# Input tile `xa` made a ring of three, with its load moved to the head of the sync engine's step

A Trainium2 kernel in raw Bass, reviewed for correctness before it was run.

## The reference

~~~python
import numpy as np
import jax
import jax.numpy as jnp
def _softmax(x, axis=-1):
    return jax.nn.softmax(x, axis=axis)
def _gelu(x):
    return jax.nn.gelu(x, approximate=True)
def _silu(x):
    return jax.nn.silu(x)
def _sigmoid(x):
    return jax.nn.sigmoid(x)
def _layernorm(x, axis=-1, eps=1e-05):
    m = jnp.mean(x, axis=axis, keepdims=True)
    v = jnp.var(x, axis=axis, keepdims=True)
    return (x - m) / jnp.sqrt(v + eps)
def _scatter_add(tgt, idx, src, axis=0):
    return tgt.at[idx].add(src)
def _segment_sum(src, seg, n):
    return jax.ops.segment_sum(src, seg, n)
kernel_name = 'mk_seq_postln_d1_jaxref_r8_d03870'
def setup_inputs(seed: int=0):
    np.random.seed(seed)
    _w = jnp.asarray
    def _L0_attn_setup():
        import jax, jax.numpy as jnp
        import numpy as np
        import math
        D_MODEL = 128
        NUM_HEADS = 16
        HEAD = D_MODEL // NUM_HEADS
        EPS = 1e-05
        def _layernorm(x, w, b):
            mean = jnp.mean(x, axis=-1, keepdims=True)
            var = jnp.var(x, axis=-1, keepdims=True)
            return (x - mean) * w / jnp.sqrt(var + EPS) + b
        key = jax.random.key(seed)
        ks = jax.random.split(key, 5)
        x = jax.random.normal(ks[0], (2, 256, D_MODEL), dtype=jnp.float32)
        wq = jax.random.uniform(ks[1], (NUM_HEADS, D_MODEL, HEAD), dtype=jnp.float32) * 0.02
        wk = jax.random.uniform(ks[2], (NUM_HEADS, D_MODEL, HEAD), dtype=jnp.float32) * 0.02
        wv = jax.random.uniform(ks[3], (NUM_HEADS, D_MODEL, HEAD), dtype=jnp.float32) * 0.02
        wo = jax.random.uniform(ks[4], (D_MODEL, D_MODEL), dtype=jnp.float32) * 0.02
        ln_w = jnp.ones((D_MODEL,), dtype=jnp.float32)
        ln_b = jnp.zeros((D_MODEL,), dtype=jnp.float32)
        return {'x': x, 'ln_w': ln_w, 'ln_b': ln_b, 'wq': wq, 'wk': wk, 'wv': wv, 'wo': wo}
    _L0_attn_in = _L0_attn_setup()
    def _L0_ffn_setup():
        import jax, jax.numpy as jnp
        import numpy as np
        ALPHA = 1.0
        key = jax.random.key(seed)
        ks = jax.random.split(key, 7)
        B, S, IN, OUT = (8, 1024, 128, 128)
        RANK, DDIM, UDIM = (4, 100, 50)
        return {'hidden_states': jax.random.normal(ks[0], (B, S, IN), dtype=jnp.float32), 'W': jax.random.normal(ks[1], (OUT, IN), dtype=jnp.float32) * 0.02, 'b': jax.random.normal(ks[2], (OUT,), dtype=jnp.float32) * 0.02, 'lora_down': jax.random.normal(ks[3], (RANK, DDIM), dtype=jnp.float32) * 0.1, 'lora_up': jax.random.normal(ks[4], (UDIM, RANK), dtype=jnp.float32) * 0.1, 'down_aux': jax.random.normal(ks[5], (DDIM, IN), dtype=jnp.float32) * 0.03, 'up_aux': jax.random.normal(ks[6], (OUT, UDIM), dtype=jnp.float32) * 0.03}
    _L0_ffn_in = _L0_ffn_setup()
    _d = {'L0_attn_x': _L0_attn_in['x'], 'L0_attn_ln_w': _L0_attn_in['ln_w'], 'L0_attn_ln_b': _L0_attn_in['ln_b'], 'L0_attn_wq': _L0_attn_in['wq'], 'L0_attn_wk': _L0_attn_in['wk'], 'L0_attn_wv': _L0_attn_in['wv'], 'L0_attn_wo': _L0_attn_in['wo'], 'L0_ffn_W': _L0_ffn_in['W'], 'L0_ffn_b': _L0_ffn_in['b'], 'L0_ffn_lora_down': _L0_ffn_in['lora_down'], 'L0_ffn_lora_up': _L0_ffn_in['lora_up'], 'L0_ffn_down_aux': _L0_ffn_in['down_aux'], 'L0_ffn_up_aux': _L0_ffn_in['up_aux']}
    _x0 = _d['L0_attn_x']
    _d['L0_attn_x'] = jax.random.normal(jax.random.fold_in(jax.random.key(seed), 1), (32, 256, 128), dtype=_x0.dtype)
    del _x0
    return _d
def reference(L0_attn_x, L0_attn_ln_w, L0_attn_ln_b, L0_attn_wq, L0_attn_wk, L0_attn_wv, L0_attn_wo, L0_ffn_W, L0_ffn_b, L0_ffn_lora_down, L0_ffn_lora_up, L0_ffn_down_aux, L0_ffn_up_aux):
    def _L0_attn_ref(x, ln_w, ln_b, wq, wk, wv, wo):
        import jax, jax.numpy as jnp
        import numpy as np
        import math
        D_MODEL = 128
        NUM_HEADS = 16
        HEAD = D_MODEL // NUM_HEADS
        EPS = 1e-05
        def _layernorm(x, w, b):
            mean = jnp.mean(x, axis=-1, keepdims=True)
            var = jnp.var(x, axis=-1, keepdims=True)
            return (x - mean) * w / jnp.sqrt(var + EPS) + b
        y = _layernorm(x, ln_w, ln_b)
        seq_len = y.shape[-2]
        q = jnp.einsum('bsd,hde->bhse', y, wq)
        k = jnp.einsum('bsd,hde->bhse', y, wk)
        v = jnp.einsum('bsd,hde->bhse', y, wv)
        scores = jnp.einsum('bhse,bhte->bhst', q, k) / math.sqrt(HEAD)
        causal = jnp.triu(jnp.full((seq_len, seq_len), -jnp.inf, dtype=scores.dtype), k=1)
        scores = scores + causal
        weights = jax.nn.softmax(scores, axis=-1)
        attn = jnp.einsum('bhst,bhte->bshe', weights, v)
        attn = attn.reshape(*attn.shape[:-2], -1)
        out = attn @ wo
        return out + x
    def _L0_ffn_ref(hidden_states, W, b, lora_down, lora_up, down_aux, up_aux):
        import jax, jax.numpy as jnp
        import numpy as np
        ALPHA = 1.0
        lilora_weight = up_aux @ (lora_up @ (lora_down @ down_aux))
        base = jnp.einsum('bsi,oi->bso', hidden_states, W) + b
        delta = jnp.einsum('bsi,oi->bso', hidden_states, lilora_weight)
        return base + ALPHA * delta
    x = L0_attn_x
    x = _layernorm(x + _L0_attn_ref(x, L0_attn_ln_w, L0_attn_ln_b, L0_attn_wq, L0_attn_wk, L0_attn_wv, L0_attn_wo), axis=-1)
    x = _layernorm(x + _L0_ffn_ref(x, L0_ffn_W, L0_ffn_b, L0_ffn_lora_down, L0_ffn_lora_up, L0_ffn_down_aux, L0_ffn_up_aux), axis=-1)
    return x
_drawn_inputs = setup_inputs
def setup_inputs(seed=0):
    import zlib
    import numpy as np
    out = dict(_drawn_inputs(seed))
    spreads = {'L0_attn_ln_w': (1.0, 0.6), 'L0_attn_ln_b': (0.0, 0.8)}
    factors = {'L0_attn_wq': 8.0,
     'L0_attn_wk': 8.0,
     'L0_attn_wv': 8.0,
     'L0_attn_wo': 8.0,
     'L0_ffn_b': 8.553,
     'L0_ffn_lora_down': 3.965,
     'L0_ffn_lora_up': 4.372,
     'L0_ffn_down_aux': 3.672,
     'L0_ffn_up_aux': 4.074}
    for name, (base, spread) in spreads.items():
        noise = np.random.default_rng([zlib.crc32(name.encode()), seed]).standard_normal(out[name].shape)
        drawn = base * np.exp(spread * noise) if base else spread * noise
        out[name] = jnp.asarray(drawn.astype(out[name].dtype))
    for name, factor in factors.items():
        out[name] = (out[name] * factor).astype(out[name].dtype)
    return out
~~~

## The kernel before

This version passed the check below.

~~~python
from contextlib import ExitStack
import concourse.bass as bass
from concourse import mybir
F32 = mybir.dt.float32
BF16 = mybir.dt.bfloat16
ALU = mybir.AluOpType
ACT = mybir.ActivationFunctionType
P = 128
BATCHES, SEQ, D = 32, 256, 128
HEADS = 16
HD = D // HEADS
NB = SEQ // P
PARTS = 3
PART_ROWS = PARTS * HD
SPLIT_ROWS = PARTS * PART_ROWS
MAX_PARTS = 2
SCORE_ROWS = SPLIT_ROWS + MAX_PARTS
GROUP = 4
GROUPS = HEADS // GROUP
HALF = HEADS // 2
VW = P // GROUP
PW = SEQ + P
EPS = 1e-5
SCALE = float(HD) ** -0.5
LOWEST = -3.0e38
RING = 3
FIRST, LAST = -4, BATCHES + 2
LOOP_FROM = 4
LOOP_TO = LOOP_FROM + (BATCHES - 4 - LOOP_FROM) // RING * RING
RANK, DDIM, UDIM = 4, 100, 50
class Iteration:
    def __init__(self, eng, base, u, cache):
        self.eng, self.base, self.u, self.cache = eng, base, u, cache
        self.static = isinstance(base, int)
    def runs(self, offset):
        return not self.static or 0 <= self.base + self.u + offset < BATCHES
    def batch(self, offset):
        return self.base + (self.u + offset)
    def ring(self, offset):
        return ((self.base if self.static else LOOP_FROM) + self.u + offset) % RING
    def done(self, offset, per=1):
        c = self.u + offset + 1
        if self.static:
            return per * min(max(0, self.base + c), BATCHES)
        if (c, per) not in self.cache:
            self.cache[c, per] = self.eng.snap((self.base + c) * per if per > 1 else self.base + c)
        return self.cache[c, per]
def iterate(eng, step):
    for it in range(FIRST, LOOP_FROM):
        step(Iteration(eng, it, 0, {}))
    with eng.Fori(LOOP_FROM, LOOP_TO - RING + 1, RING) as base:
        cache = {}
        for u in range(RING):
            step(Iteration(eng, base, u, cache))
    for it in range(LOOP_TO, LAST + 1):
        step(Iteration(eng, it, 0, {}))
def build(nc, x, ln_w, ln_b, wq, wk, wv, wo, w_t, bias, down_t, up_t, down_aux, up_aux_t, out):
    with ExitStack() as ctx:
        def sb(name, shape, dt=F32):
            return ctx.enter_context(nc.sbuf_tensor(name, shape, dt))
        def sem(name):
            return ctx.enter_context(nc.semaphore(name))
        def sems(name, n):
            return [sem(f"{name}{i}") for i in range(n)]
        max_bank = [ctx.enter_context(nc.psum_tensor(f"max_bank{i}", [P, 512], F32)) for i in range(2)]
        score_bank = [ctx.enter_context(nc.psum_tensor(f"score_bank{i}", [P, 512], F32)) for i in range(2)]
        pv_bank = [ctx.enter_context(nc.psum_tensor(f"pv_bank{i}", [P, 512], F32)) for i in range(2)]
        bank6 = ctx.enter_context(nc.psum_tensor("bank6", [P, 512], F32))
        bank7 = ctx.enter_context(nc.psum_tensor("bank7", [P, 512], F32))
        ident = sb("ident", [P, P])
        ident_b = sb("ident_b", [P, P], BF16)
        causal = sb("causal", [P, SEQ])
        ones_row = sb("ones_row", [1, P])
        wq_s, wk_s, wv_s, wo_s = (sb(n, [P, D]) for n in ("wq_s", "wk_s", "wv_s", "wo_s"))
        wf_s = sb("wf_s", [P, D])
        w_raw = sb("w_raw", [P, D])
        lnw_s, lnb_s = sb("lnw_s", [P, 1]), sb("lnb_s", [P, 1])
        bias_row = sb("bias_row", [1, D])
        bias_s = sb("bias_s", [P, D])
        down_s, up_s = sb("down_s", [DDIM, RANK]), sb("up_s", [RANK, UDIM])
        daux_s, uaux_s = sb("daux_s", [DDIM, D]), sb("uaux_s", [UDIM, D])
        low1, low2 = sb("low1", [RANK, D]), sb("low2", [UDIM, D])
        zero_rows = sb("zero_rows", [MAX_PARTS * HEADS, SEQ], BF16)
        xa = sb("xa", [P, NB, D])
        power = sb("power", [P, NB])
        st1, mv1, ve1, rs1 = sb("st1", [P, NB, 6]), sb("mv1", [P, NB, 2]), sb("ve1", [P, NB]), sb("rs1", [P, NB])
        xhat = sb("xhat", [P, NB, D])
        yT = sb("yT", [P, SEQ])
        parts = sb("parts", [P, PARTS, 2, SEQ], BF16)
        rest = sb("rest", [P, 2, SEQ])
        v_ext = [sb(f"v_ext{i}", [P, NB, HEADS, VW]) for i in range(RING)]
        qx = [sb(f"qx{i}", [P, HEADS, SEQ], BF16) for i in range(RING)]
        kx = [sb(f"kx{i}", [P, HEADS, SEQ], BF16) for i in range(RING)]
        rowmax = [sb(f"rowmax{i}", [P, NB, HALF]) for i in range(2)]
        mpart = [sb(f"mpart{i}", [P, NB, MAX_PARTS, HALF], BF16) for i in range(2)]
        mT = [sb(f"mT{i}", [MAX_PARTS * HALF, SEQ], BF16) for i in range(2)]
        probs = sb("probs", [P, HEADS, 2 * SEQ])
        pv_s = [sb(f"pv_s{i}", [P, SEQ]) for i in range(2)]
        rden = [sb(f"rden{i}", [P, NB, GROUP]) for i in range(2)]
        attn = sb("attn", [P, NB, D])
        attnT = sb("attnT", [P, SEQ])
        xr = sb("xr", [P, NB, D])
        z = sb("z", [P, NB, D])
        st2, mv2, ve2, rs2 = sb("st2", [P, NB, 6]), sb("mv2", [P, NB, 2]), sb("ve2", [P, NB]), sb("rs2", [P, NB])
        nm2, nm3 = sb("nm2", [P, NB]), sb("nm3", [P, NB])
        x1 = sb("x1", [P, NB, D])
        x1b = sb("x1b", [P, NB, D])
        x1T = sb("x1T", [P, SEQ])
        f = sb("f", [P, NB, D])
        st3, mv3, ve3, rs3 = sb("st3", [P, NB, 6]), sb("mv3", [P, NB, 2]), sb("ve3", [P, NB]), sb("rs3", [P, NB])
        y = sb("y", [P, NB, D])
        q_rows = nc.dram_tensor("q_rows", [(PART_ROWS + MAX_PARTS) * HEADS, SEQ], BF16).ap()
        k_rows = nc.dram_tensor("k_rows", [(2 * PARTS - 1) * P, SEQ], BF16).ap()
        s_w = sem("weights_loaded")
        s_const = sem("constants_made")
        s_zero = sem("zero_rows_made_and_stored")
        s_const2 = sem("buffers_filled")
        s_low = sem("low_rank_product")
        s_lowc = sem("low_rank_copied")
        s_xa, s_xr, s_st = sem("xa_loaded"), sem("xr_loaded"), sem("y_stored")
        s_nm3 = sem("shift3")
        s_ve1, s_ve2, s_ve3 = (sem(f"variance_plus_eps{i}") for i in (1, 2, 3))
        s_stat1, s_mv1, s_rs1, s_xhat = sem("stats1"), sem("mean_var1"), sem("rstd1"), sem("xhat_ready")
        s_xT, s_yT = sem("xT_in_bank6"), sem("yT_ready")
        s_qk, s_p1, s_rest, s_p2, s_p3 = (sem("qk_in_bank6"), sem("parts1_ready"), sem("rest_ready"),
                                          sem("parts2_ready"), sem("parts3_ready"))
        s_q_stored = sem("q_stored")
        s_stored = sem("k_stored")
        s_expand = sem("heads_expanded")
        s_v, s_vx = sem("v_in_bank6"), sem("v_ext_ready")
        s_mscore, s_mread = sems("max_scores_in_bank_h", HEADS), sems("row_max_of_h", HEADS)
        s_mp1, s_mp2 = sems("max_part1_", 2), sems("max_part2_", 2)
        s_mTp, s_mT = sems("maxT_in_bank", 2), sems("maxT_ready", 2)
        s_mrow = sems("max_rows_loaded", 2)
        s_score, s_exp = sems("scores_in_bank_h", HEADS), sems("exp_of_h", HEADS)
        s_mask = sems("probs_masked_group", GROUPS)
        s_pv, s_pvs = sems("pv_in_bank_group", GROUPS), sems("pv_copied_group", GROUPS)
        s_ot, s_rden, s_norm = sems("pvT_in_bank_group", GROUPS), sems("rden_group", GROUPS), sems("attn_group", GROUPS)
        s_aT, s_aTs = sem("attnT_in_bank7"), sem("attnT_ready")
        s_wo, s_z = sem("out_in_bank7"), sem("z_ready")
        s_stat2, s_mv2, s_rs2, s_nm2, s_x1 = sem("stats2"), sem("mean_var2"), sem("rstd2"), sem("shift2"), sem("x1_ready")
        s_x1b, s_x1T, s_x1Ts = sem("x1_plus_bias"), sem("x1T_in_bank6"), sem("x1T_ready")
        s_ff, s_f = sem("linear_in_bank6"), sem("f_ready")
        s_stat3, s_mv3, s_rs3, s_y = sem("stats3"), sem("mean_var3"), sem("rstd3"), sem("y_ready")
        weights = [(wq_s, wq), (wk_s, wk), (wv_s, wv), (wo_s, wo), (w_raw, w_t), (lnw_s, ln_w), (lnb_s, ln_b),
                   (bias_row, bias), (down_s, down_t), (up_s, up_t), (daux_s, down_aux), (uaux_s, up_aux_t)]
        N_W = 16 * len(weights)
        N_CONST = 7
        EXPAND = 16 * 2 * PARTS
        STORES = 16 * 2
        MAX_ROWS = 16 * MAX_PARTS
        s_passed = {e: sem(f"waits_passed_{e}") for e in ("sp", "pool", "dve")}
        def alone(eng, name):
            eng.sem_inc(s_passed[name], 1)
        block = ctx.enter_context(nc.Block())
        def rows(dram, batch):
            return dram[bass.ds(batch, 1), :, :].rearrange("o (n p) d -> p (o n) d", p=P)
        @block.sync
        def _(sp):
            sp.dma_start(xa[:, :, :], rows(x, 0)).then_inc(s_xa, 16)
            for tile, dram in weights:
                sp.dma_start(tile[:, :], dram[:, :]).then_inc(s_w, 16)
            sp.wait_ge(s_zero, 1)
            sp.dma_start(q_rows[PARTS * P:, :], zero_rows[:, :]).then_inc(s_zero, 16)
            sp.wait_ge(s_zero, 17)
            sp.wait_ge(s_const2, 2)
            def store_parts(it):
                for dram, which, first, n, stored in ((q_rows, 0, 0, PARTS, s_q_stored), (k_rows, 1, 0, PARTS, s_stored),
                                                      (k_rows, 1, PARTS, PARTS - 1, s_stored)):
                    sp.dma_start(dram[first * P:(first + n) * P, :].rearrange("(i p) s -> p i s", p=P),
                                 parts[:, 0:n, which, :]).then_inc(stored, 16)
            def expand(it):
                r = it.ring(2)
                q, k = (t.rearrange("(r h) s -> r h s", h=HEADS) for t in (q_rows, k_rows))
                sp.wait_ge(s_q_stored, it.done(2, 16))
                for turn in range(PARTS):
                    a, n = turn * PART_ROWS, PART_ROWS + (MAX_PARTS if turn == PARTS - 1 else 0)
                    sp.dma_start(qx[r][a:a + n, :, :], q[0:n, :, :]).then_inc(s_expand, 16)
                sp.wait_ge(s_stored, it.done(2, STORES))
                for turn in range(PARTS):
                    a = turn * PART_ROWS
                    sp.dma_start(kx[r][a:a + PART_ROWS, :, :],
                                 k[turn * HD:turn * HD + PART_ROWS, :, :]).then_inc(s_expand, 16)
            def max_rows(it, half, offset):
                sp.wait_ge(s_mT[half], it.done(offset))
                for part in range(MAX_PARTS):
                    sp.dma_start(qx[it.ring(offset)][SPLIT_ROWS + part:SPLIT_ROWS + part + 1,
                                                     half * HALF:(half + 1) * HALF, :],
                                 mT[half][part * HALF:(part + 1) * HALF, :]).then_inc(s_mrow[half], 16)
            def step(it):
                if it.runs(0):
                    max_rows(it, 1, 0)
                if it.runs(2):
                    sp.wait_ge(s_expand, it.done(1, EXPAND))
                    alone(sp, "sp")
                    sp.wait_ge(s_p3, it.done(2))
                    store_parts(it)
                    sp.wait_ge(s_score[HEADS - 1], it.done(-1))
                    alone(sp, "sp")
                    expand(it)
                if it.runs(4) and it.runs(3):
                    sp.wait_ge(s_xhat, it.done(3))
                    sp.dma_start(xa[:, :, :], rows(x, it.batch(4))).then_inc(s_xa, 16)
                if it.runs(1):
                    max_rows(it, 0, 1)
                if it.runs(0):
                    sp.wait_ge(s_z, it.done(-1))
                    sp.dma_start(xr[:, :, :], rows(x, it.batch(0))).then_inc(s_xr, 16)
                if it.runs(-3):
                    sp.wait_ge(s_y, it.done(-3))
                    sp.dma_start(rows(out, it.batch(-3)), y[:, :, :]).then_inc(s_st, 16)
            iterate(sp, step)
            sp.wait_ge(s_st, 16 * BATCHES)
        @block.gpsimd
        def _(pool):
            for t in kx:
                ins = pool.memset(t[:, :, :], -1.0)
            ins.then_inc(s_const2, 1)
            pool.memset(ident[:, :], 0.0).then_inc(s_const, 1)
            pool.memset(ident_b[:, :], 0.0).then_inc(s_const, 1)
            pool.memset(causal[:, :], 0.0).then_inc(s_const, 1)
            pool.memset(power[:, :], -0.5).then_inc(s_const, 1)
            pool.wait_ge(s_const, 4)
            for m in (ident, ident_b):
                pool.affine_select(out=m[:, :], in_=m[:, :], compare_op=ALU.not_equal, fill=1.0,
                                   base=0, pattern=[[-1, P]], channel_multiplier=1).then_inc(s_const, 1)
            pool.affine_select(out=causal[:, P:SEQ], in_=causal[:, P:SEQ], compare_op=ALU.is_ge, fill=LOWEST,
                               base=0, pattern=[[-1, P]], channel_multiplier=1).then_inc(s_const, 1)
            def split_max(it, half, offset):
                pool.wait_ge(s_mread[half * HALF + HALF - 1], it.done(offset))
                pool.wait_ge(s_mTp[half], it.done(offset - 1))
                alone(pool, "pool")
                pool.tensor_copy(mpart[half][:, :, 0, :], rowmax[half][:, :, :]).then_inc(s_mp1[half], 1)
                pool.wait_ge(s_mp1[half], it.done(offset))
                pool.tensor_tensor(mpart[half][:, :, 1, :], rowmax[half][:, :, :], mpart[half][:, :, 0, :],
                                   ALU.subtract).then_inc(s_mp2[half], 1)
            def mask(it, group, offset):
                for h in range(GROUP * group, GROUP * group + GROUP):
                    pool.wait_ge(s_exp[h], it.done(offset))
                alone(pool, "pool")
                t = probs[:, GROUP * group:GROUP * group + GROUP, :].rearrange("p h (c s) -> p (h c) s", s=SEQ)[:, :, 0:P]
                pool.affine_select(out=t, in_=t, compare_op=ALU.is_ge, fill=0.0, base=0,
                                   pattern=[[0, GROUP * NB], [1, P]], channel_multiplier=-1)\
                    .then_inc(s_mask[group], 1)
            def normalise1(it, n):
                if n == 0:
                    pool.wait_ge(s_rs1, it.done(3))
                    pool.wait_ge(s_xT, it.done(2))
                    alone(pool, "pool")
                ins = pool.tensor_scalar(xhat[:, n, :], xa[:, n, :], mv1[:, n, 0:1], rs1[:, n:n + 1],
                                         ALU.subtract, ALU.mult)
                if n == NB - 1:
                    ins.then_inc(s_xhat, 1)
            def rstd(it, ve, rs, added, signal, offset):
                pool.wait_ge(added, it.done(offset))
                pool.tensor_tensor(rs[:, :], ve[:, :], power[:, :], ALU.pow).then_inc(signal, 1)
            def step(it):
                if it.runs(0):
                    split_max(it, 1, 0)
                if it.runs(-1):
                    mask(it, GROUPS - 1, -1)
                if it.runs(3):
                    normalise1(it, 0)
                if it.runs(-2):
                    rstd(it, ve2, rs2, s_ve2, s_rs2, -2)
                if it.runs(0):
                    mask(it, 0, 0)
                if it.runs(2):
                    pool.wait_ge(s_p2, it.done(2))
                    pool.tensor_tensor(parts[:, 2, :, :], rest[:, :, :], parts[:, 1, :, :],
                                       ALU.subtract).then_inc(s_p3, 1)
                if it.runs(3):
                    normalise1(it, 1)
                if it.runs(1):
                    split_max(it, 0, 1)
                if it.runs(0):
                    mask(it, 1, 0)
                if it.runs(-2):
                    pool.wait_ge(s_x1, it.done(-2))
                    pool.wait_ge(s_f, it.done(-3))
                    pool.tensor_tensor(x1b[:, :, :], x1[:, :, :],
                                       bias_s[:, :].rearrange("p (o d) -> p o d", o=1).to_broadcast([P, NB, D]),
                                       ALU.add).then_inc(s_x1b, 1)
                if it.runs(0):
                    mask(it, 2, 0)
                if it.runs(-3):
                    rstd(it, ve3, rs3, s_ve3, s_rs3, -3)
                if it.runs(4):
                    rstd(it, ve1, rs1, s_ve1, s_rs1, 4)
            iterate(pool, step)
        @block.scalar
        def _(act):
            def bank6_and_7(it, h):
                if h == 14 and it.runs(3):
                    act.wait_ge(s_xT, it.done(3))
                    act.wait_ge(s_v, it.done(2))
                    act.activation(yT[:, :], bank6[:, 0:SEQ], ACT.Identity, bias=lnb_s[:, :], scale=lnw_s[:, :])\
                        .then_inc(s_yT, 1)
                if h == 1 and it.runs(-1):
                    copy_pv(it, 2, -1)
                if h == 5 and it.runs(-2):
                    act.wait_ge(s_nm2, it.done(-2))
                    act.wait_ge(s_x1T, it.done(-3))
                    act.wait_ge(s_x1b, it.done(-3))
                    for n in range(NB):
                        ins = act.activation(x1[:, n, :], z[:, n, :], ACT.Identity, bias=nm2[:, n:n + 1],
                                             scale=rs2[:, n:n + 1])
                    ins.then_inc(s_x1, 1)
                if h == 1 and it.runs(2):
                    act.wait_ge(s_qk, it.done(2))
                    act.wait_ge(s_q_stored, it.done(1, 16))
                    act.wait_ge(s_stored, it.done(1, STORES))
                    act.activation(parts[:, 0, :, :], bank6[:, :].rearrange("p (a s) -> p a s", a=2), ACT.Copy)\
                        .then_inc(s_p1, 1)
                if h == 3 and it.runs(0):
                    copy_maxT(it, 1, 0, bank7)
                if h == 5 and it.runs(-1):
                    copy_pv(it, 3, -1)
                if h == 3 and it.runs(2):
                    act.wait_ge(s_rest, it.done(2))
                    act.activation(parts[:, 1, :, :], rest[:, :, :], ACT.Copy).then_inc(s_p2, 1)
                if h == 5 and it.runs(2):
                    act.wait_ge(s_v, it.done(2))
                    act.wait_ge(s_pv[GROUPS - 1], it.done(-1))
                    act.wait_ge(s_const2, 2)
                    act.activation(v_ext[it.ring(2)][:, :, :, 0:HD],
                                   bank6[:, 0:SEQ].rearrange("p (n h e) -> p n h e", n=NB, h=HEADS), ACT.Copy)\
                        .then_inc(s_vx, 1)
                if h == 8 and it.runs(-2):
                    act.wait_ge(s_x1T, it.done(-2))
                    act.wait_ge(s_ff, it.done(-3))
                    act.activation(x1T[:, :], bank6[:, 0:SEQ], ACT.Copy).then_inc(s_x1Ts, 1)
                if h == 9 and it.runs(0):
                    copy_pv(it, 0, 0)
                if h == 11 and it.runs(-1):
                    act.wait_ge(s_aT, it.done(-1))
                    act.wait_ge(s_wo, it.done(-2))
                    act.activation(attnT[:, :], bank7[:, 0:SEQ], ACT.Copy).then_inc(s_aTs, 1)
                if h == 11 and it.runs(1):
                    copy_maxT(it, 0, 1, bank6)
                if h == 13 and it.runs(0):
                    copy_pv(it, 1, 0)
                if h == 15 and it.runs(-3):
                    act.wait_ge(s_nm3, it.done(-3))
                    act.wait_ge(s_st, it.done(-4, 16))
                    for n in range(NB):
                        ins = act.activation(y[:, n, :], f[:, n, :], ACT.Identity, bias=nm3[:, n:n + 1],
                                             scale=rs3[:, n:n + 1])
                    ins.then_inc(s_y, 1)
            def copy_pv(it, group, offset):
                act.wait_ge(s_pv[group], it.done(offset))
                act.wait_ge(s_ot[(group + 2) % GROUPS], it.done(offset if group >= 2 else offset - 1))
                act.activation(pv_s[group % 2][:, :], pv_bank[group % 2][:, 0:SEQ], ACT.Copy)\
                    .then_inc(s_pvs[group], 1)
            def copy_maxT(it, half, offset, bank):
                act.wait_ge(s_mTp[half], it.done(offset))
                act.wait_ge(s_mrow[half], it.done(offset - 1, MAX_ROWS))
                act.activation(mT[half][:, :], bank[:, :].bitcast(BF16)[0:MAX_PARTS * HALF, 0:SEQ], ACT.Copy)\
                    .then_inc(s_mT[half], 1)
            def step(it):
                for h in range(HEADS):
                    if it.runs(0):
                        act.wait_ge(s_score[h], it.done(0))
                        act.wait_ge(s_pv[h // GROUP], it.done(-1))
                        act.activation(probs[:, h, 0:PW], score_bank[h % 2][:, 0:PW], ACT.Exp, scale=SCALE)\
                            .then_inc(s_exp[h], 1)
                    bank6_and_7(it, h)
            act.wait_ge(s_w, N_W)
            iterate(act, step)
        @block.vector
        def _(dve):
            dve.memset(zero_rows[:, :], 0.0).then_inc(s_zero, 1)
            for t in qx:
                dve.memset(t[64:P, :, :].bitcast(F32), 0.0)
            for t in v_ext:
                dve.memset(t[:, :, :, :], 0.0)
            ins = dve.memset(ones_row[:, :], 1.0)
            ins.then_inc(s_lowc, 1)
            dve.wait_ge(s_lowc, 1)
            for t in v_ext:
                ins = dve.memset(t[:, :, :, HD:HD + 1], 1.0)
            ins.then_inc(s_const2, 1)
            dve.wait_ge(s_low, 1)
            dve.tensor_copy(bias_s[:, :], bank6[:, 0:D])
            dve.tensor_copy(low1[:, :], bank7[0:RANK, 0:D]).then_inc(s_lowc, 1)
            dve.wait_ge(s_low, 2)
            dve.tensor_copy(low2[:, :], bank7[0:UDIM, 0:D]).then_inc(s_lowc, 1)
            dve.wait_ge(s_low, 3)
            dve.tensor_tensor(wf_s[:, :], bank7[:, 0:D], w_raw[:, :], ALU.add).then_inc(s_lowc, 1)
            dve.wait_ge(s_const, N_CONST)
            def stats(source, st, signal):
                for n in range(NB):
                    ins = dve.bn_stats(st[:, n, :], source[:, n, :])
                ins.then_inc(signal, 1)
            def aggregate(st, mv, signal):
                for n in range(NB):
                    ins = dve.bn_aggr(mv[:, n, :], st[:, n, :])
                ins.then_inc(signal, 1)
            def add_eps(mv, ve, signal):
                dve.tensor_scalar(ve[:, :], mv[:, :, 1:2].rearrange("p n o -> p (n o)"), EPS, None, ALU.add)\
                    .then_inc(signal, 1)
            def pvT(group):
                return pv_bank[group % 2][:, SEQ:2 * SEQ].rearrange("p (n g w) -> p n g w", n=NB, g=GROUP)
            def reciprocal(it, group, offset):
                dve.wait_ge(s_ot[group], it.done(offset))
                dve.reciprocal(rden[group % 2][:, :, :], pvT(group)[:, :, :, HD]).then_inc(s_rden[group], 1)
            def divide(it, group, offset):
                dve.wait_ge(s_rden[group], it.done(offset))
                if group == 0:
                    dve.wait_ge(s_aT, it.done(offset - 1))
                o = attn[:, :, group * GROUP * HD:(group + 1) * GROUP * HD].rearrange("p n (g e) -> p n g e", g=GROUP)
                dve.tensor_tensor(o, pvT(group)[:, :, :, 0:HD],
                                  rden[group % 2][:, :, :].rearrange("p n (g o) -> p n g o", o=1).to_broadcast([P, NB, GROUP, HD]),
                                  ALU.mult).then_inc(s_norm[group], 1)
            NORMS = {4: (2, -1), 8: (3, -1), 12: (0, 0), 0: (1, -1)}
            def shift(mv, rs, nm, signal):
                dve.scalar_tensor_tensor(out=nm[:, :], in0=mv[:, :, 0:1].rearrange("p n o -> p (n o)"), scalar=-1.0,
                                         in1=rs[:, :], op0=ALU.mult, op1=ALU.mult).then_inc(signal, 1)
            def side(it, h):
                if h == 15 and it.runs(-1):
                    dve.wait_ge(s_wo, it.done(-1))
                    dve.wait_ge(s_xr, it.done(-1, 16))
                    dve.wait_ge(s_x1, it.done(-2))
                    dve.scalar_tensor_tensor(out=z[:, :, :], in0=xr[:, :, :], scalar=2.0,
                                             in1=bank7[:, 0:SEQ].rearrange("p (n d) -> p n d", n=NB),
                                             op0=ALU.mult, op1=ALU.add).then_inc(s_z, 1)
                if h == 0 and it.runs(-2):
                    dve.wait_ge(s_z, it.done(-2))
                    stats(z, st2, s_stat2)
                if h == 1 and it.runs(-2):
                    dve.wait_ge(s_stat2, it.done(-2))
                    alone(dve, "dve")
                    aggregate(st2, mv2, s_mv2)
                if h == 2 and it.runs(-2):
                    dve.wait_ge(s_mv2, it.done(-2))
                    add_eps(mv2, ve2, s_ve2)
                if h == 4 and it.runs(-2):
                    dve.wait_ge(s_rs2, it.done(-2))
                    shift(mv2, rs2, nm2, s_nm2)
                if h == 2 and it.runs(2):
                    dve.wait_ge(s_p1, it.done(2))
                    dve.wait_ge(s_p3, it.done(1))
                    dve.tensor_tensor(rest[:, :, :], bank6[:, :].rearrange("p (a s) -> p a s", a=2),
                                      parts[:, 0, :, :], ALU.subtract).then_inc(s_rest, 1)
                if h == 7 and it.runs(-3):
                    dve.wait_ge(s_ff, it.done(-3))
                    dve.wait_ge(s_x1b, it.done(-3))
                    dve.wait_ge(s_y, it.done(-4))
                    dve.tensor_tensor(f[:, :, :], bank7[:, 0:SEQ].rearrange("p (n d) -> p n d", n=NB), x1b[:, :, :],
                                      ALU.add).then_inc(s_f, 1)
                if h == 9 and it.runs(-3):
                    dve.wait_ge(s_f, it.done(-3))
                    stats(f, st3, s_stat3)
                if h == 10 and it.runs(-3):
                    dve.wait_ge(s_stat3, it.done(-3))
                    alone(dve, "dve")
                    aggregate(st3, mv3, s_mv3)
                if h == 11 and it.runs(-3):
                    dve.wait_ge(s_mv3, it.done(-3))
                    add_eps(mv3, ve3, s_ve3)
                if h == 14 and it.runs(-3):
                    dve.wait_ge(s_rs3, it.done(-3))
                    shift(mv3, rs3, nm3, s_nm3)
                if h == 11 and it.runs(4):
                    dve.wait_ge(s_xa, it.done(4, 16))
                    stats(xa, st1, s_stat1)
                if h == 12 and it.runs(4):
                    dve.wait_ge(s_stat1, it.done(4))
                    alone(dve, "dve")
                    aggregate(st1, mv1, s_mv1)
                if h == 13 and it.runs(4):
                    dve.wait_ge(s_mv1, it.done(4))
                    add_eps(mv1, ve1, s_ve1)
            def step(it):
                for h in range(HEADS):
                    group, offset = NORMS.get(h, (None, 0))
                    if group is not None and it.runs(offset):
                        reciprocal(it, group, offset)
                    if it.runs(1):
                        half, c = h // HALF, h % HALF
                        dve.wait_ge(s_mscore[h], it.done(1))
                        if c == 0:
                            dve.wait_ge(s_mp2[half], it.done(0))
                        alone(dve, "dve")
                        for n, (a, b) in enumerate(((0, P), (P, PW))):
                            ins = dve.tensor_tensor_reduce(max_bank[h % 2][:, a:b], max_bank[h % 2][:, a:b],
                                                           causal[:, SEQ - (b - a):SEQ], 1.0, LOWEST, ALU.add, ALU.max,
                                                           rowmax[half][:, n, c:c + 1])
                        ins.then_inc(s_mread[h], 1)
                    if group is not None and it.runs(offset):
                        divide(it, group, offset)
                    side(it, h)
            iterate(dve, step)
        @block.tensor
        def _(pe):
            pe.wait_ge(s_w, N_W)
            pe.wait_ge(s_lowc, 1)
            pe.matmul(bank6[:, 0:D], ones_row[:, :], bias_row[:, :], start=True, stop=True)
            pe.matmul(bank7[0:RANK, 0:D], down_s[:, :], daux_s[:, :], start=True, stop=True).then_inc(s_low, 1)
            pe.wait_ge(s_lowc, 2)
            pe.matmul(bank7[0:UDIM, 0:D], up_s[:, :], low1[:, :], start=True, stop=True).then_inc(s_low, 1)
            pe.wait_ge(s_lowc, 3)
            pe.matmul(bank7[:, 0:D], low2[:, :], uaux_s[:, :], start=True, stop=True).then_inc(s_low, 1)
            pe.wait_ge(s_lowc, 4)
            pe.wait_ge(s_const, N_CONST)
            pe.wait_ge(s_const2, 2)
            def max_scores(it, h):
                q, k = qx[it.ring(1)], kx[it.ring(1)]
                if h == 0:
                    pe.wait_ge(s_expand, it.done(1, EXPAND))
                pe.wait_ge(s_mread[(h - 2) % HEADS], it.done(1 if h >= 2 else 0))
                bank = max_bank[h % 2]
                pe.matmul(bank[:, 0:P], q[:, h, 0:P], k[:, h, 0:P], start=True, stop=True)
                pe.matmul(bank[:, P:PW], q[:, h, P:SEQ], k[:, h, 0:SEQ],
                          start=True, stop=True).then_inc(s_mscore[h], 1)
            def scores(it, h):
                q, k = qx[it.ring(0)], kx[it.ring(0)]
                if h % HALF == 0:
                    pe.wait_ge(s_mrow[h // HALF], it.done(0, MAX_ROWS))
                pe.wait_ge(s_exp[(h - 2) % HEADS], it.done(0 if h >= 2 else -1))
                bank = score_bank[h % 2]
                pe.matmul(bank[:, 0:SEQ], k[:, h, 0:P], q[:, h, :], start=True, stop=True)
                pe.matmul(bank[:, SEQ:PW], k[:, h, P:SEQ], q[:, h, P:SEQ],
                          start=True, stop=True).then_inc(s_score[h], 1)
            def pv(it, group, offset, n):
                r = it.ring(offset)
                if n == 0:
                    pe.wait_ge(s_mask[group], it.done(offset))
                    pe.wait_ge(s_norm[(group + 2) % GROUPS], it.done(offset if group >= 2 else offset - 1))
                    if group == 0:
                        pe.wait_ge(s_vx, it.done(offset))
                for g in range(GROUP):
                    h = GROUP * group + g
                    bank = pv_bank[group % 2][VW * g:VW * g + VW, :]
                    ins = pe.matmul(bank[:, n * P:SEQ], v_ext[r][:, n, h, :],
                                    probs[:, h, 0:SEQ] if n == 0 else probs[:, h, SEQ:PW],
                                    start=(n == 0), stop=(n == NB - 1), skip_group_check=True)
                if n == NB - 1:
                    ins.then_inc(s_pv[group], 1)
            def transpose2(bank, source, signal, at=0):
                for n in range(NB):
                    ins = pe.transpose(bank[:, at + n * P:at + n * P + P], source(n), ident[:, :])
                ins.then_inc(signal, 1)
            def pv_transpose(it, group, offset):
                pe.wait_ge(s_pvs[group], it.done(offset))
                transpose2(pv_bank[group % 2], lambda n: pv_s[group % 2][:, n * P:n * P + P], s_ot[group], at=SEQ)
            def max_transpose(it, half, offset, bank):
                pe.wait_ge(s_mp2[half], it.done(offset))
                for n in range(NB):
                    ins = pe.transpose(bank[:, :].bitcast(BF16)[0:MAX_PARTS * HALF, n * P:n * P + P],
                                       mpart[half][:, n, :, :].rearrange("p a h -> p (a h)"), ident_b[:, :])
                ins.then_inc(s_mTp[half], 1)
            def linear(bank, source, weight, signal):
                for n in range(NB):
                    ins = pe.matmul(bank[:, n * D:n * D + D], source[:, n * P:n * P + P], weight[:, :],
                                    start=True, stop=True)
                ins.then_inc(signal, 1)
            def in_bank6(it, h):
                if h == 0 and it.runs(2):
                    pe.wait_ge(s_yT, it.done(2))
                    pe.matmul(bank6[:, 0:SEQ], wq_s[:, :], yT[:, :], start=True, stop=True)
                    pe.matmul(bank6[:, SEQ:2 * SEQ], wk_s[:, :], yT[:, :], start=True, stop=True).then_inc(s_qk, 1)
                if h == 4 and it.runs(2):
                    pe.wait_ge(s_rest, it.done(2))
                    linear(bank6, yT, wv_s, s_v)
                if h == 8 and it.runs(-2):
                    pe.wait_ge(s_vx, it.done(2))
                    pe.wait_ge(s_mT[0], it.done(0))
                    pe.wait_ge(s_x1Ts, it.done(-3))
                    pe.wait_ge(s_x1, it.done(-2))
                    transpose2(bank6, lambda n: x1[:, n, :], s_x1T)
                if h == 10 and it.runs(1):
                    pe.wait_ge(s_vx, it.done(2))
                    pe.wait_ge(s_x1Ts, it.done(-2))
                    max_transpose(it, 0, 1, bank6)
                if h == 13 and it.runs(3):
                    pe.wait_ge(s_vx, it.done(2))
                    pe.wait_ge(s_x1Ts, it.done(-2))
                    pe.wait_ge(s_mT[0], it.done(1))
                    pe.wait_ge(s_xhat, it.done(3))
                    transpose2(bank6, lambda n: xhat[:, n, :], s_xT)
            def in_bank7(it, h):
                if h == 2 and it.runs(0):
                    pe.wait_ge(s_z, it.done(-2))
                    max_transpose(it, 1, 0, bank7)
                if h == 5 and it.runs(-3):
                    pe.wait_ge(s_mT[1], it.done(0))
                    pe.wait_ge(s_z, it.done(-2))
                    pe.wait_ge(s_f, it.done(-4))
                    pe.wait_ge(s_x1Ts, it.done(-3))
                    linear(bank7, x1T, wf_s, s_ff)
                if h == 10 and it.runs(-1):
                    pe.wait_ge(s_mT[1], it.done(0))
                    pe.wait_ge(s_z, it.done(-2))
                    pe.wait_ge(s_f, it.done(-3))
                    pe.wait_ge(s_norm[3], it.done(-1))
                    transpose2(bank7, lambda n: attn[:, n, :], s_aT)
                if h == 13 and it.runs(-1):
                    pe.wait_ge(s_aTs, it.done(-1))
                    linear(bank7, attnT, wo_s, s_wo)
            PVS = {3: (3, -1, 0), 4: (3, -1, 1), 7: (0, 0, 0), 8: (0, 0, 1), 11: (1, 0, 0), 12: (1, 0, 1),
                   15: (2, 0, 0), 0: (2, -1, 1)}
            PVTS = {7: (3, -1), 11: (0, 0), 15: (1, 0), 3: (2, -1)}
            def step(it):
                for h in range(HEADS):
                    if it.runs(1):
                        max_scores(it, h)
                    if it.runs(0):
                        scores(it, h)
                    if h in PVS:
                        group, offset, n = PVS[h]
                        if it.runs(offset):
                            pv(it, group, offset, n)
                    if h in PVTS:
                        group, offset = PVTS[h]
                        if it.runs(offset):
                            pv_transpose(it, group, offset)
                    in_bank6(it, h)
                    in_bank7(it, h)
            iterate(pe, step)
def kernel(**inputs):
    import numpy as np
    import concourse.bacc as bacc
    from concourse.bass_utils import run_bass_kernel_spmd
    def of(name):
        return np.asarray(inputs[name])
    def heads_inner(w):
        return w.transpose(1, 2, 0).reshape(D, D)
    arrays = {
        "x": of("L0_attn_x"),
        "ln_w": of("L0_attn_ln_w").reshape(D, 1),
        "ln_b": of("L0_attn_ln_b").reshape(D, 1),
        "wq": heads_inner(of("L0_attn_wq")),
        "wk": heads_inner(of("L0_attn_wk")),
        "wv": of("L0_attn_wv").transpose(1, 0, 2).reshape(D, D),
        "wo": of("L0_attn_wo"),
        "w_t": of("L0_ffn_W").T,
        "bias": of("L0_ffn_b").reshape(1, D),
        "down_t": of("L0_ffn_lora_down").T,
        "up_t": of("L0_ffn_lora_up").T,
        "down_aux": of("L0_ffn_down_aux"),
        "up_aux_t": of("L0_ffn_up_aux").T,
    }
    arrays = {f"in_{k}": np.ascontiguousarray(a) for k, a in arrays.items()}
    nc = bacc.Bacc("TRN2", target_bir_lowering=False, num_devices=1)
    args = [nc.dram_tensor(k, a.shape, mybir.dt.from_np(a.dtype), kind="ExternalInput").ap() for k, a in arrays.items()]
    out = nc.dram_tensor("out", (BATCHES, SEQ, D), F32, kind="ExternalOutput").ap()
    build(nc, *args, out)
    r = run_bass_kernel_spmd(nc, [arrays], core_ids=[0])
    return r.results[0]["out"]
~~~

## The change

The change takes the load of the next input batch off the tail of the first normalisation. `xa` becomes a ring of `RING` = 3 tiles. The load of batch it+4 is issued at the start of the step, as soon as the batch that last used its slot (it+1) has been normalised. The statistics on the vector engine and the normalisation on the pool engine index the ring with `it.ring(4)` and `it.ring(3)`, so input traffic overlaps several steps of work.

~~~diff
--- before.py
+++ after.py
@@ -80,9 +80,9 @@
         down_s, up_s = sb("down_s", [DDIM, RANK]), sb("up_s", [RANK, UDIM])
         daux_s, uaux_s = sb("daux_s", [DDIM, D]), sb("uaux_s", [UDIM, D])
         low1, low2 = sb("low1", [RANK, D]), sb("low2", [UDIM, D])
         zero_rows = sb("zero_rows", [MAX_PARTS * HEADS, SEQ], BF16)
-        xa = sb("xa", [P, NB, D])
+        xa = [sb(f"xa{i}", [P, NB, D]) for i in range(RING)]
         power = sb("power", [P, NB])
         st1, mv1, ve1, rs1 = sb("st1", [P, NB, 6]), sb("mv1", [P, NB, 2]), sb("ve1", [P, NB]), sb("rs1", [P, NB])
         xhat = sb("xhat", [P, NB, D])
         yT = sb("yT", [P, SEQ])
@@ -156,9 +156,9 @@
         def rows(dram, batch):
             return dram[bass.ds(batch, 1), :, :].rearrange("o (n p) d -> p (o n) d", p=P)
         @block.sync
         def _(sp):
-            sp.dma_start(xa[:, :, :], rows(x, 0)).then_inc(s_xa, 16)
+            sp.dma_start(xa[0][:, :, :], rows(x, 0)).then_inc(s_xa, 16)
             for tile, dram in weights:
                 sp.dma_start(tile[:, :], dram[:, :]).then_inc(s_w, 16)
             sp.wait_ge(s_zero, 1)
             sp.dma_start(q_rows[PARTS * P:, :], zero_rows[:, :]).then_inc(s_zero, 16)
@@ -187,8 +187,11 @@
                     sp.dma_start(qx[it.ring(offset)][SPLIT_ROWS + part:SPLIT_ROWS + part + 1,
                                                      half * HALF:(half + 1) * HALF, :],
                                  mT[half][part * HALF:(part + 1) * HALF, :]).then_inc(s_mrow[half], 16)
             def step(it):
+                if it.runs(4) and it.runs(3):
+                    sp.wait_ge(s_xhat, it.done(1))
+                    sp.dma_start(xa[it.ring(4)][:, :, :], rows(x, it.batch(4))).then_inc(s_xa, 16)
                 if it.runs(0):
                     max_rows(it, 1, 0)
                 if it.runs(2):
                     sp.wait_ge(s_expand, it.done(1, EXPAND))
@@ -197,11 +200,8 @@
                     store_parts(it)
                     sp.wait_ge(s_score[HEADS - 1], it.done(-1))
                     alone(sp, "sp")
                     expand(it)
-                if it.runs(4) and it.runs(3):
-                    sp.wait_ge(s_xhat, it.done(3))
-                    sp.dma_start(xa[:, :, :], rows(x, it.batch(4))).then_inc(s_xa, 16)
                 if it.runs(1):
                     max_rows(it, 0, 1)
                 if it.runs(0):
                     sp.wait_ge(s_z, it.done(-1))
@@ -246,9 +246,9 @@
                 if n == 0:
                     pool.wait_ge(s_rs1, it.done(3))
                     pool.wait_ge(s_xT, it.done(2))
                     alone(pool, "pool")
-                ins = pool.tensor_scalar(xhat[:, n, :], xa[:, n, :], mv1[:, n, 0:1], rs1[:, n:n + 1],
+                ins = pool.tensor_scalar(xhat[:, n, :], xa[it.ring(3)][:, n, :], mv1[:, n, 0:1], rs1[:, n:n + 1],
                                          ALU.subtract, ALU.mult)
                 if n == NB - 1:
                     ins.then_inc(s_xhat, 1)
             def rstd(it, ve, rs, added, signal, offset):
@@ -462,9 +462,9 @@
                     dve.wait_ge(s_rs3, it.done(-3))
                     shift(mv3, rs3, nm3, s_nm3)
                 if h == 11 and it.runs(4):
                     dve.wait_ge(s_xa, it.done(4, 16))
-                    stats(xa, st1, s_stat1)
+                    stats(xa[it.ring(4)], st1, s_stat1)
                 if h == 12 and it.runs(4):
                     dve.wait_ge(s_stat1, it.done(4))
                     alone(dve, "dve")
                     aggregate(st1, mv1, s_mv1)
~~~

## The check

The check is the build for the chip, then a run in the instruction-level simulator with its race detector on. The run must end, and the outputs must be finite and agree with the reference within bounds. The ways it can end:

A. it passes
B. a data race: two accesses to the same memory (SBUF, PSUM or DRAM) that nothing orders, a PSUM bank conflict among them
C. a semaphore race: a wait that different increments can meet, or an increment or clear that is not ordered with a wait and can change what the wait sees
D. deadlock or hang: instructions wait on each other for ever, whether the build finds the cycle, the simulator stops, or the run times out
E. NaN or inf turns up in an output or on the way
F. wrong values: finite, but they differ from the reference by more than the check allows
G. a read of memory that was never written or still holds another tile's data, or an access out of bounds
H. the build refuses the kernel: no space, an operand or instruction that the hardware rules do not allow, or a check of the builder such as low-precision accumulation
I. the chip stops the program with an error

## The review, before the run

**Slots of `xa`: safe.** Batch it+4 shares a slot with batch it+1. `sp.wait_ge(s_xhat, it.done(1))` asks for it+2, which is the count after batch it+1. That xhat follows `s_rs1`, `s_ve1`, `s_mv1` and `s_stat1`, so the earlier `bn_stats` reads are covered too. Static steps use (base+u+offset)%3. The loop substitutes `LOOP_FROM` and steps by 3, so writer and both readers agree. Batch 0 lands in `xa[0]`, as the prologue has it.

**Counts, bounds, space: safe.** There are 32 loads of 16, and the last wait is 512. The loop covers steps 4 to 27, so the highest batch is 31. The two added tiles cost 2 KiB per partition on roughly 125 KiB.

**Deadlock: none found.** xhat(it+1) comes from pool step it-2, which needs the load from SP step it-3. The moved wait adds no cycle.

**Semaphore `s_xa`: doubtful.** In the old code the load of batch b+1 waited for `s_xhat` of batch b. That implied the vector engine had already passed its `s_xa` wait for batch b, so one load was in flight at a time.

- Step -3 now waits for `s_xhat` >= max(0, -1) = 0 and issues batch 1. Step -2 waits for 0 again and issues batch 2.
- Between these loads and batch 0, SP waits only on `s_zero` and `s_const2`. Neither says anything about `s_xa`.
- Loads 0, 1 and 2 can therefore be in flight together, each adding 16 to one semaphore.
- `dve.wait_ge(s_xa, it.done(4, 16))` asks for 16, then 32, then 48. Increments of load 1 can help meet 16, and increments of load 2 can help meet 32.

The Trainium skill's page "DMA: Bandwidth & Descriptors" says that completion is not FIFO per issuing engine, and that in-flight transfers sharing a semaphore need one semaphore per slot.

In steady state nothing closes this either. SP leaves step it-1 after `s_mT[0]` of batch it, which needs only the vector engine's h=9. The wait for load it+3 stands at h=11, and the new `s_xhat` target is already old.

The other DMA semaphores avoid this. `s_q_stored` is separate from `s_stored`, `xr` waits for `s_z`, and expansions wait for the previous `s_expand` total.

**`mv1` and `ve1`: also doubtful.** These stayed single. The old chain `s_xhat` → load → `s_xa` also kept `aggregate(st1, mv1, s_mv1)` for batch b+1 behind `normalise1` for batch b.

- In steady state another chain holds. DVE h=12 waits for `s_ot[0]`, which PE signals after its h=11 wait on `s_mask[1]`. The pool signals that after `normalise1(it, 1)`.
- In step -3 neither `runs(0)` nor `runs(1)` is true. DVE h=12 then writes batch 1's `mv1` after `s_xa` and `s_stat1` only, while the pool reads `mv1[:, n, 0:1]` for batch 0. Nothing orders the two.
- `add_eps` at h=13 can likewise overwrite `ve1` against the pool's `rstd` read.

This is a real data race on its own, but it lies behind the `s_xa` >= 32 wait at h=11. The ambiguous semaphore waits come earlier in the run.

**Other hand-offs: unchanged.** `xhat` is guarded by `s_xT`. PSUM, masks, scores and numerics are untouched.

Least trust: the single `s_xa` shared by three ring slots, then the single `mv1`/`ve1`. The main uncertainty is which report comes first. If the detector treated transfers of one queue as ordered, the `mv1` race would be the verdict.

A 4%, B 30%, C 60%, D 2%, E 0.5%, F 2%, G 0.5%, H 0.5%, I 0.5%

Forecast: C

## The result

The version failed with a semaphore race.

~~~text
SemaphoreRace: DVE (I-2187) waits for semaphore $106 xa_loaded >= 32, which can be met by SP (I-70) (incremented it to 32) and also by SP (I-72) (incremented it to 48): on hardware the wait may pass after either.
~~~

## The repair

A later version passed the same check. Against the failing version:

~~~diff
--- before.py
+++ after.py
@@ -190,6 +190,8 @@
             def step(it):
                 if it.runs(4) and it.runs(3):
                     sp.wait_ge(s_xhat, it.done(1))
+                    sp.wait_ge(s_stat1, it.done(3))
+                    alone(sp, "sp")
                     sp.dma_start(xa[it.ring(4)][:, :, :], rows(x, it.batch(4))).then_inc(s_xa, 16)
                 if it.runs(0):
                     max_rows(it, 1, 0)
@@ -466,6 +468,7 @@
                     stats(xa[it.ring(4)], st1, s_stat1)
                 if h == 12 and it.runs(4):
                     dve.wait_ge(s_stat1, it.done(4))
+                    dve.wait_ge(s_xhat, it.done(3))
                     alone(dve, "dve")
                     aggregate(st1, mv1, s_mv1)
                 if h == 13 and it.runs(4):
~~~

## Which parts matter

Each of these was run through the same check:

- only the part of the repair at lines 193 to 193 (from `sp.dma_start(xa[it.ring(4)][:, :, :], rows(x, it.batch(4))).then_inc(s`) of the failing version: failed with a data race ("RaceCondition: Single-core race (core 0) / WRITE(mv1) without proper synchronization with prior op READ(mv1) which is Pool instruction #17, but this WRITE is only synchronized with Pool instructions through #15. / Prior Instruction I-499 :  PL TensorScalarPtr out=[dt.float32@xhat_set:[[256, 128], [1, 128]]] in=[dt.float32@xa0_set:[[256, 128], [1, 128]], dt.float32@mv1_set:[[4, 128], [1, 1]], dt.float32@rs1_set:[[2, 128], [1, 1]]] op0=AluOpType.subtract reverse0=False op1=AluOpType.mult reverse1=False apply_transpose=False is_tensor_scalar_addr=False is_s")
- only the part of the repair at lines 469 to 469 (from `alone(dve, "dve")`) of the failing version: failed with a semaphore race, as before

## Why

**The fault.** All three slots of the `xa` ring count their loads on one semaphore, `s_xa`. The moved wait no longer keeps two of those loads apart.

Before the change, the load of batch it+4 stood behind `sp.wait_ge(s_xhat, it.done(3))`. The xhat of batch it+3 can only exist after the vector engine has passed its `s_xa` wait for that batch. So one load at most was in flight, and each multiple of 16 belonged to one load.

After the change the wait is `sp.wait_ge(s_xhat, it.done(1))`. It protects the slot, since batch it+4 replaces batch it+1, but it says nothing of batch it+3.

- Step -4 issues no load, because `it.runs(3)` is false.
- Step -3 waits for max(0, -1) = 0 and loads batch 1, which takes `s_xa` to 32.
- Step -2 waits for 0 and loads batch 2, which takes it to 48.
- Step -3 on SP does nothing else, so the two loads are issued back to back.
- In its own step -3 the vector engine reaches `dve.wait_ge(s_xa, it.done(4, 16))` with 16 × 2 = 32.

The totals in the message, 32 for I-70 and 48 for I-72, are therefore the loads of batches 1 and 2. I-2187 is the vector engine's wait for batch 1.

**The repair.** It has two parts, each curing a different fault.

`sp.wait_ge(s_stat1, it.done(3))` cures the reported one. It asks for it+4 signals, so the statistics of batch it+3 are done and the vector engine is past `s_xa` >= 16 × (it+4). At step -2 it asks for 2, so batch 2 is loaded only after the wait for 32 has passed. The order is real; the check is not merely silenced.

Run alone, this part removes the reported semaphore race and uncovers a data race: a write of `mv1` against a pool instruction that reads `mv1` and `xa0`.

That second fault comes from the same lost order. `mv1` stayed a single tile, and the old load chain had kept `aggregate(st1, mv1, s_mv1)` for one batch behind `normalise1` for the batch before. `dve.wait_ge(s_xhat, it.done(3))` restores this directly. It covers `ve1` too: `add_eps` follows the aggregate, and the xhat it waits for follows the pool's `rstd` read.

Run alone, the second part fails as before, since it puts no wait on SP between the two loads. Both parts are needed.

`alone(sp, "sp")` only increments a semaphore that nothing in the printed kernel waits for, so it orders no engine behind another. Whether the build needs it after two waits in a row was not run apart.

**Not settled.**

- The report names 32, not 16. SP's `sp.wait_ge(s_zero, 17)` awaits a later DMA from the same issuing engine, which may be why load 0 is not mixed with load 1. No run shows it.
- The run stopped before the loop. By the code, `sp.wait_ge(s_z, it.done(-1))` in SP's step it-1 waits for a signal that the vector engine gives at h=15 of its own step it-1, past its `s_xa` wait for batch it+3. So from step 2 on the loads are kept apart even in the failing version; no run shows it.
- A semaphore per ring slot should also remove the `s_xa` ambiguity, but not the `mv1` race (not run).

## On a chip

Probably yes: the Trainium skill's page "DMA: Bandwidth & Descriptors" says each of a DMA's engines adds its own increment, and reports stale partitions when two transfers in flight share a semaphore. From 16, four engines done with both loads and eight done with one give 16 + 8 + 8 = 32 while four engines have not landed batch 1, so `stats` would read bytes not yet loaded. The `mv1` overwrite rests on the code and on the partial run's report: in step -3 nothing holds the vector engine back until the pool has read it; no chip run is shown.

## The review in hindsight

The forecast was right in letter and in cause. The deciding step was to ask what the removed wait had implied beyond slot reuse: "That implied the vector engine had already passed its `s_xa` wait for batch b". Putting numbers into `done(1)` for steps -3 and -2 then gave two waits for 0 and the threshold 32. The review also found the `mv1` race as a second fault behind the first, which the run of the first repair part confirmed.

One detail was too loose and one was wrong.

- It held that load 1 can help meet 16 because `s_zero` says nothing of `s_xa`. The wait for 17 awaits a DMA issued after load 0. By the Trainium skill's "DMA: Bandwidth & Descriptors", a semaphore write lands after every earlier write of its SDMA engine. If that DMA uses all the engines load 0 uses, load 0 has landed. The tool reported 32, not 16.
- For the steady state it stopped at `s_mT[0]` and placed the vector engine at h=9. Later in the same step SP also passes `sp.wait_ge(s_z, it.done(-1))`. In step it-1 that asks for it-1 signals, and the vector engine gives the last of them at h=15 of its own step it-1, after the `s_xa` wait for batch it+3 at h=11. From step 2 on this closes the ambiguity, so the claim that nothing closes it in steady state was wrong. In step 0 and step 1 the count is no help: in the step before, the wait is not reached or asks for 0.

## What to carry to other kernels

When a buffer becomes a ring and its load moves earlier, list everything the old wait implied, not only that the slot is free. Where a wait is to show that one load alone has landed, and not the total of several, check that the load's semaphore has at most one transfer in flight, by a wait showing the previous threshold was passed or by a semaphore per slot whose reuse waits for that slot's consumer. Then look at the single tiles derived from the buffer, such as statistics, whose reuse may have been ordered only through the old load. Put numbers into the first few steps, where waits clamped to 0 order nothing.
